# A change to a kernel

A Trainium2 kernel in Tile for eight cores. Each change is traced through the code before it is run; then its result is given, and at the end why.

## The reference

~~~python
import numpy as np
import jax
import jax.numpy as jnp
def _softmax(x, axis=-1):
    return jax.nn.softmax(x, axis=axis)
def _gelu(x):
    return jax.nn.gelu(x, approximate=True)
def _silu(x):
    return jax.nn.silu(x)
def _sigmoid(x):
    return jax.nn.sigmoid(x)
def _layernorm(x, axis=-1, eps=1e-5):
    m = jnp.mean(x, axis=axis, keepdims=True)
    v = jnp.var(x, axis=axis, keepdims=True)
    return (x - m) / jnp.sqrt(v + eps)
def _scatter_add(tgt, idx, src, axis=0):
    return tgt.at[idx].add(src)
def _segment_sum(src, seg, n):
    return jax.ops.segment_sum(src, seg, n)
kernel_name = 'mk_adj_resnorm_d1_adj_512_9267eb'
def setup_float32(seed: int = 0):
    np.random.seed(seed)
    _w = jnp.asarray
    def _rec_inputs():
        import jax
        import jax.numpy as jnp
        _gk = jax.random.key(0)
        x = -0.0002928 + 1 * jax.random.normal(jax.random.fold_in(_gk, 1), (16, 1024, 512), jnp.float32)
        _w = (1.0 + jnp.arange(1024, dtype=jnp.float32)) ** -0.5
        _w = _w / _w.mean()
        _pij = jnp.clip(0.00390625 * _w[:, None] * _w[None, :], 0.0, 1.0)
        _a = jax.random.uniform(jax.random.fold_in(_gk, 2), (1024, 1024)) < _pij
        _af = _a.astype(jnp.float32)
        adj = _af
        return x, adj
    x, adj = _rec_inputs()
    def _L0_gnn_setup():
        import jax, jax.numpy as jnp
        import numpy as np
        B, N, D, H = (4, 2048, 512, 8)
        HD = D // H
        key = jax.random.key(0)
        ks = jax.random.split(key, 10)
        x = jax.random.normal(ks[0], (B, N, D), dtype=jnp.float32)
        adj = (jax.random.uniform(ks[1], (N, N)) < 0.1).astype(jnp.float32)
        s = 1.0 / np.sqrt(D)
        Wq = jax.random.normal(ks[2], (D, D), dtype=jnp.float32) * s
        Wk = jax.random.normal(ks[3], (D, D), dtype=jnp.float32) * s
        Wv = jax.random.normal(ks[4], (D, D), dtype=jnp.float32) * s
        Wo = jax.random.normal(ks[5], (D, D), dtype=jnp.float32) * s
        bq = jnp.zeros((D,), jnp.float32)
        bk = jnp.zeros((D,), jnp.float32)
        bv = jnp.zeros((D,), jnp.float32)
        bo = jnp.zeros((D,), jnp.float32)
        return {'x': x, 'adj': adj, 'Wq': Wq, 'bq': bq, 'Wk': Wk, 'bk': bk, 'Wv': Wv, 'bv': bv, 'Wo': Wo, 'bo': bo}
    _L0_gnn_all = _L0_gnn_setup()
    _L0_gnn_in = {k: v for k, v in _L0_gnn_all.items() if k in ('Wq', 'bq', 'Wk', 'bk', 'Wv', 'bv', 'Wo', 'bo', )}
    del _L0_gnn_all
    return {
        "x": x,
        "adj": adj,
        "L0_gnn_Wq": _L0_gnn_in["Wq"],
        "L0_gnn_bq": _L0_gnn_in["bq"],
        "L0_gnn_Wk": _L0_gnn_in["Wk"],
        "L0_gnn_bk": _L0_gnn_in["bk"],
        "L0_gnn_Wv": _L0_gnn_in["Wv"],
        "L0_gnn_bv": _L0_gnn_in["bv"],
        "L0_gnn_Wo": _L0_gnn_in["Wo"],
        "L0_gnn_bo": _L0_gnn_in["bo"],
    }
def reference_float32(x, adj, L0_gnn_Wq, L0_gnn_bq, L0_gnn_Wk, L0_gnn_bk, L0_gnn_Wv, L0_gnn_bv, L0_gnn_Wo, L0_gnn_bo):
    import jax
    import jax.numpy as jnp
    def _L0_gnn_ref(x, adj, Wq, bq, Wk, bk, Wv, bv, Wo, bo):
        import jax, jax.numpy as jnp
        import numpy as np
        B, N, D, H = (4, 2048, 512, 8)
        HD = D // H
        b, n, d = x.shape
        q = (x @ Wq + bq).reshape(b, n, H, HD)
        k = (x @ Wk + bk).reshape(b, n, H, HD)
        v = (x @ Wv + bv).reshape(b, n, H, HD)
        scores = jnp.einsum('bqhd,bkhd->bhqk', q, k) / jnp.sqrt(jnp.float32(HD))
        scores = scores + (1.0 - adj)[None, None, :, :] * -1000000000.0
        attn = jax.nn.softmax(scores, axis=-1)
        out = jnp.einsum('bhqk,bkhd->bqhd', attn, v).reshape(b, n, d)
        return out @ Wo + bo
    x = _layernorm(x + _L0_gnn_ref(x, adj, L0_gnn_Wq, L0_gnn_bq, L0_gnn_Wk, L0_gnn_bk, L0_gnn_Wv, L0_gnn_bv, L0_gnn_Wo, L0_gnn_bo), axis=-1)
    return x
def setup_inputs():
    return {k: jnp.asarray(v).astype(jnp.bfloat16) for k, v in setup_float32(0).items()}
def reference(**inputs):
    out = reference_float32(**{k: v.astype(jnp.float32) for k, v in inputs.items()})
    return jax.tree.map(lambda v: v.astype(jnp.bfloat16), out)
~~~

## The kernel

This version passes the check below.

~~~python
import concourse.bass as bass
import concourse.tile as tile
from concourse import mybir
from concourse.kernels.custom_comms.operand import get_peer_info
from concourse.libnrt import PhysicalAddress, logical_to_physical_core_id
from contextlib import ExitStack
BF = mybir.dt.bfloat16
F32 = mybir.dt.float32
ALU = mybir.AluOpType
AF = mybir.ActivationFunctionType
ET = mybir.EngineType
N, D, H, HD = 1024, 512, 8, 64
NB = 2
KT = N // 128
BIG = 3.0e38
TINY = 1.0e-30
EPS = 1e-5
CHUNKS = ((512, 512), (512, 256, 128, 128))
PT_BUFS = 10
SB0 = 12
ON_ACT = [(1, 4), (1, 5), (1, 6), (1, 7)]
BUFS = {"m": 2, "s": 3, "pt": PT_BUFS}
LEAD0, LEAD1, V0, VLEAD, VSTEP, BKEY, OKEY, OSTEP = 1.5, 2.5, .2, 4, .5, 2, 2, .6
GROUPS = [(0, 1), (2, 3), (4, 5), (6, 7), (8, 9), (10,), (11,), (12,), (13,), (14,), (15,)]
def input_shard_spec():
    return {"x": (("core_a", "core_b", "hbm"), None, None)}
AT_X = {(0, 0): 4.1, (0, 1): 7.9, (1, 0): 21.0, (1, 1): 23.0}
AT_W = {"K0": 4.9, "Q0": 5.7, "K": 14.4, "Q": 15.6, "V": 9.6, "O": 26.0}
AT_M = (13.2, 19.5)
SMIN, SHUN, HOR = 3, 3, -1
def stages(chunks):
    return [(b, p, sum(qs[:i]), qn) for b, qs in enumerate(chunks) for i, qn in enumerate(qs) for p in range(H // 2)]
def plan_tasks():
    tasks = {}
    def add(name, eng, dur, deps, key, alloc=None, free=None, at=0.0, lag=0.0):
        tasks[name] = dict(eng=eng, dur=dur, deps=list(deps), key=key, alloc=alloc, free=free, at=at, lag=lag)
    STAGES = stages(CHUNKS)
    first = {}
    for s, (b, p, q0, qn) in enumerate(STAGES):
        for k in (("K", b, p), ("Q", b, p, q0 // 512), ("V", b)):
            first.setdefault(k, s)
    for (k, b, *a), s in first.items():
        early = s - (LEAD1 if b else LEAD0)
        if k in "KQ":
            for h in range(2) if k == "K" else a[1:]:
                nm = (k, b, a[0], h)
                at = max(AT_X[(b, h)], AT_W[k if a[0] else k + "0"])
                add(nm, "PE", 1.05, [], early + (.1 * h if k == "K" else .05), alloc="m", at=at)
                add((k + "e", *nm[1:]), "DVE", .66, [nm], s, free="m", at=6.3)
        else:
            for kt in range(KT):
                add(("V", b, kt), "PE", 1.05, [], V0 + .1 * kt if s == 0 else s - VLEAD + VSTEP * kt, alloc="m",
                    at=max(AT_X[(b, kt // 4)], AT_W["V"]))
                add(("Ve", b, kt), "ACT", .478, [("V", b, kt)], s, free="m")
    for h in range(2):
        add(("MP", h), "DVE", 1.135, [], 0, at=AT_M[h])
    add(("B", 0), "PE", 1.05, [], BKEY, alloc="m", at=AT_W["O"])
    add(("Be", 0), "DVE", .6, [("B", 0)], 0, free="m")
    add(("B", 1), "PE", .27, [("Be", 0)], BKEY, alloc="m")
    add(("Be", 1), "DVE", .6, [("B", 1)], 0, free="m")
    for i in range(4):
        add(("P", i), "POOL", 4.0, [("Be", 1)], i, at=AT_W["O"] + 7)
    need = {}
    for s, (b, p, q0, qn) in enumerate(STAGES):
        nu, nk = qn // 64, 512 // qn
        for u in range(nu):
            halves = {kt // 4 for kt in range(u * nk, u * nk + nk)}
            add(("S", s, u), "PE", .263, [("Ke", b, p, h) for h in halves] + [("Qe", b, p, q0 // 512)], s, alloc="s")
            add(("X", s, u), "ACT", .904, [("S", s, u)], s + .5, alloc="pt" if u % 2 == 0 else None, free="s")
            if u % 2:
                add(("M", s, u // 2), "DVE", 1.135 if qn == 512 else 1.2,
                    [("X", s, u - 1), ("X", s, u), ("MP", q0 // 512)], s + .5)
        parts = max(1, qn // 256)
        per = qn // 128 // parts
        for part in range(parts):
            add(("AV", s, part), "PE", .54 * per, [("M", s, i) for i in range(nu // 2)] + [("Ve", b, kt) for kt in range(KT)],
                s + 1, alloc="m", free="pt" if part == parts - 1 else None)
            add(("N", s, part), "DVE", .25 + .15 * per, [("AV", s, part)], s, free="m")
            for j in range(per):
                need.setdefault((b, q0 // 128 + part * per + j), []).append((s, q0 // 128, ("N", s, part)))
    for (b, qt), d in need.items():
        s, qt0, _ = max(d)
        key = s + OKEY + OSTEP * (qt - qt0)
        add(("T", b, qt), "PE", .27, [n for _, _, n in d], key, alloc="m")
        add(("Te", b, qt), "ACT", .48, [("T", b, qt)], 0, free="m")
        add(("O", b, qt), "PE", 1.05, [("Te", b, qt), ("P", 2 * b + qt // 4)], key + .01, alloc="m")
        add(("Y", b, qt), "DVE", .6, [("O", b, qt)], 0, free="m")
        add(("L", b, qt), "DVE", .75, [("Y", b, qt)], 0)
        done = ("L", b, qt)
        if (b, qt) in ON_ACT:
            done = ("Z", b, qt)
            add(done, "ACT", .48, [("L", b, qt)], 0, lag=1.0)
        add(("G", b, qt), "DMA", 4.0, [done], 8 * b + qt, lag=3.5 if done[0] == "Z" else 7.0)
    return tasks
def plan_order(tasks, bufs, lat=.13, switch=.11, log=None):
    users, waits, ready = {}, {}, {}
    pend = {"PE": set(), "ACT": set(), "DVE": set(), "POOL": set(), "DMA": set()}
    for n, t in tasks.items():
        waits[n] = len(t["deps"])
        ready[n] = t["at"]
        for d in t["deps"]:
            users.setdefault(d, []).append(n)
        if not t["deps"]:
            pend[t["eng"]].add(n)
    units = [n[1:] for n in tasks if n[0] == "S"]
    s_next = x_next = 0
    clock = {e: 0.0 for e in pend}
    count = {k: 0 for k in bufs}
    freed = {k: {} for k in bufs}
    slot = {}
    rows = False
    order = []
    def free_at(tag, ahead=0):
        i = count[tag] + ahead - bufs[tag]
        return 0.0 if i < 0 else freed[tag].get(i)
    while len(order) < len(tasks):
        best = None
        for e in pend:
            cands = []
            for n in pend[e]:
                if n[0] == "S" and n[1:] != units[s_next] or n[0] == "X" and n[1:] != units[x_next]:
                    continue
                st = max(clock[e], ready[n])
                if tasks[n]["alloc"]:
                    at = free_at(tasks[n]["alloc"])
                    if at is None:
                        continue
                    st = max(st, at)
                cands.append((st, n))
            if cands:
                st = min(c[0] for c in cands)
                if best is None or st < best[0]:
                    best = (st, e, sorted((tasks[n]["key"], n) for t, n in cands if t <= st + 1e-9))
        st, e, now = best
        name = now[0][1]
        if e == "PE":
            sc = [n for _, n in now if n[0] == "S"]
            rest = [n for _, n in now if n[0] != "S"]
            if rest:
                name = rest[0]
            if sc:
                nfree = 0
                while nfree < bufs["s"]:
                    at = free_at("s", nfree)
                    if at is None or at > st:
                        break
                    nfree += 1
                if rows or nfree >= SMIN or not rest or nfree and nfree >= SHUN and clock["ACT"] <= st + HOR:
                    name = sc[0]
        t = tasks[name]
        end = st + t["dur"]
        if e == "PE" and (name[0] == "S") != rows:
            rows = not rows
            end += switch
        clock[e] = end
        order.append(name)
        if log is not None:
            log.append((st, end, e, name))
        pend[e].discard(name)
        s_next = min(s_next + (name[0] == "S"), len(units) - 1)
        x_next = min(x_next + (name[0] == "X"), len(units) - 1)
        if t["alloc"]:
            slot[(t["alloc"], name)] = count[t["alloc"]]
            count[t["alloc"]] += 1
        if t["free"] == "pt":
            for d in t["deps"]:
                if d[0] == "M":
                    freed["pt"][slot[("pt", ("X", d[1], 2 * d[2]))]] = end + lat
        elif t["free"]:
            freed[t["free"]][slot[(t["free"], t["deps"][0])]] = end + lat
        for d in users.get(name, []):
            waits[d] -= 1
            ready[d] = max(ready[d], end + tasks[d]["lag"] + (lat if tasks[d]["eng"] != e else 0.0))
            if waits[d] == 0:
                pend[tasks[d]["eng"]].add(d)
    return order
def kernel(tc: tile.TileContext, ins: dict, outs: list) -> None:
    nc = tc.nc
    out = outs[0]
    x = ins["x"]
    stage_dram = nc.dram_tensor("stage_dram", [SB0, 8, 128, D], BF, kind="Internal")
    groups = [list(range(8))]
    pid = nc.sync.partition_id()
    STAGES = stages(CHUNKS)
    order = plan_order(plan_tasks(), BUFS)
    with ExitStack() as es:
        P = lambda **k: es.enter_context(tc.tile_pool(**k))
        const = P(name="const", bufs=1)
        work = P(name="work", bufs=3)
        pp = P(name="pp", bufs=PT_BUFS)
        sps = P(name="sps", bufs=3, space=bass.MemoryType.PSUM)
        mps = P(name="mps", bufs=2, space=bass.MemoryType.PSUM)
        W = {n: const.tile([128, 4, D], BF, name=n) for n in ("Wv", "Wo")}
        W0 = {n: const.tile([128, 4, 128], BF, name=n + "0") for n in ("Wk", "Wq")}
        W1 = {n: const.tile([128, 4, D - 128], BF, name=n + "1") for n in ("Wk", "Wq")}
        xT = [const.tile([128, 4, N], BF, name=f"xT{b}") for b in range(NB)]
        xb = [const.tile([128, KT, D], BF, name=f"xb{b}") for b in range(NB)]
        mask = const.tile([128, KT, N], BF, name="mask")
        bqk = [const.tile([128, 4], BF, name=f"bqk{i}") for i in range(3)]
        bo_r = const.tile([1, D], BF, name="bo_r")
        ident = const.tile([128, 128], BF, name="ident")
        ones_r = const.tile([1, 128], BF, name="ones_r")
        warm = const.tile([128, 512], BF, name="warm")
        def wload(eng, t, n, c0=0, c1=D):
            eng.dma_start(out=t[:], in_=ins["L0_gnn_" + n][:, c0:c1].rearrange("(c p) n -> p c n", p=128))
        def tload(dst, src, hh):
            nc.sync.dma_start_transpose(out=dst[:, :, hh * 512:(hh + 1) * 512], in_=src[hh * 512:(hh + 1) * 512, :])
        def bload(eng, i, n):
            with nc.allow_non_contiguous_dma(reason="bias columns"):
                eng.dma_start(out=bqk[i][:], in_=ins["L0_gnn_" + n][:].rearrange("(c p) -> p c", p=128))
        nc.gpsimd.memset(warm[:], 0.0)
        tload(xT[0], x[0, :, :], 0)
        wload(nc.scalar, W0["Wk"], "Wk", 0, 128)
        wload(nc.scalar, W0["Wq"], "Wq", 0, 128)
        bload(nc.scalar, 0, "bq")
        bload(nc.scalar, 1, "bk")
        tload(xT[0], x[0, :, :], 1)
        wload(nc.sync, W["Wv"], "Wv")
        tload(mask, ins["adj"], 0)
        wload(nc.sync, W1["Wk"], "Wk", 128, D)
        wload(nc.sync, W1["Wq"], "Wq", 128, D)
        tload(mask, ins["adj"], 1)
        tload(xT[1], x[1, :, :], 0)
        tload(xT[1], x[1, :, :], 1)
        wload(nc.sync, W["Wo"], "Wo")
        bload(nc.sync, 2, "bv")
        nc.sync.dma_start(out=bo_r[:], in_=ins["L0_gnn_bo"][:].unsqueeze(0))
        for b in range(NB):
            for hh in range(2):
                nc.sync.dma_start(out=xb[b][:, hh * 4:hh * 4 + 4, :],
                                  in_=x[b, hh * 512:hh * 512 + 512, :].rearrange("(t p) d -> p t d", p=128))
        bqk_f = const.tile([128, 2, 4], F32, name="bqk_f")
        nc.gpsimd.memset(ones_r[:], 1.0)
        mhalf = const.tile([128, 1], F32, name="mhalf")
        nc.gpsimd.memset(mhalf[:], -0.5)
        nc.gpsimd.memset(ident[:], 0.0)
        nc.gpsimd.affine_select(out=ident[:], in_=ident[:], pattern=[[-1, 128]], compare_op=ALU.not_equal,
                                fill=1.0, base=0, channel_multiplier=1)
        V = [const.tile([128, KT, H, 65], BF, name=f"V{b}") for b in range(NB)]
        for b in range(NB):
            nc.gpsimd.memset(V[b][:, :, :, 64:65], 1.0)
        rz_all = const.tile([128, NB, KT, H], F32, name="rz_all")
        qT, kT, attn = {}, {}, {}
        arrive = const.tile([128, 16 - SB0, 8, D], BF, name="arrive")
        cB = const.tile([128, D], BF, name="cB")
        crow = const.tile([1, D], BF, name="crow")
        held = {}
        def bank(name):
            held[name] = t = mps.tile([128, 512], F32, name="m", tag="m")
            return t
        def do_MP(hh):
            nc.vector.tensor_scalar(mask[:, :, hh * 512:(hh + 1) * 512], mask[:, :, hh * 512:(hh + 1) * 512],
                                    BIG, TINY, op0=ALU.mult, op1=ALU.max)
        def proj(w, name, b, p, h):
            store, tag = (kT, "kT") if w == "Wk" else (qT, "qT")
            if (b, p) not in store:
                store[(b, p)] = work.tile([128, N], BF, name=tag, tag=tag, bufs=5)
            ps = bank(name)
            for c in range(4):
                nc.tensor.matmul(ps[:], lhsT=(W0[w][:, c, :] if p == 0 else W1[w][:, c, (p - 1) * 128:p * 128]), rhs=xT[b][:, c, h * 512:(h + 1) * 512],
                                 start=c == 0, stop=c == 3)
        def do_K(b, p, h):
            proj("Wk", ("K", b, p, h), b, p, h)
        def do_Q(b, p, h):
            proj("Wq", ("Q", b, p, h), b, p, h)
        def do_Ke(b, p, h):
            nc.vector.tensor_scalar(kT[(b, p)][:, h * 512:(h + 1) * 512], held.pop(("K", b, p, h))[:],
                                    bqk_f[:, 1, p:p + 1], None, op0=ALU.add)
        def do_Qe(b, p, h):
            nc.vector.tensor_scalar(qT[(b, p)][:, h * 512:(h + 1) * 512], held.pop(("Q", b, p, h))[:],
                                    bqk_f[:, 0, p:p + 1], None, op0=ALU.add)
        def do_V(b, kt):
            ps = bank(("V", b, kt))
            for c in range(4):
                nc.tensor.matmul(ps[:], lhsT=xT[b][:, c, kt * 128:(kt + 1) * 128], rhs=W["Wv"][:, c, :],
                                 start=c == 0, stop=c == 3)
        def do_Ve(b, kt):
            nc.scalar.activation(V[b][:, kt, :, 0:64], held.pop(("V", b, kt))[:].rearrange("p (h d) -> p h d", h=H), AF.Copy)
        def do_B(i):
            ps = bank(("B", i))
            if i == 0:
                for c in range(4):
                    nc.tensor.matmul(ps[0:1, :], lhsT=bqk[2][:, c:c + 1], rhs=W["Wo"][:, c, :], start=c == 0, stop=c == 3)
            else:
                nc.tensor.matmul(ps[:], lhsT=ones_r[:], rhs=crow[:], start=True, stop=True)
        def do_Be(i):
            ps = held.pop(("B", i))
            if i == 0:
                nc.vector.tensor_tensor(crow[:], ps[0:1, :], bo_r[:], op=ALU.add)
            else:
                nc.vector.tensor_copy(cB[:], ps[:])
        def do_P(i):
            xs = xb[i // 2][:, i % 2 * 4:i % 2 * 4 + 4, :]
            nc.gpsimd.tensor_tensor(xs, xs, cB[:].unsqueeze(1).to_broadcast([128, 4, D]), op=ALU.add)
        ptiles = {}
        def do_S(s, u):
            b, p, q0, qn = STAGES[s]
            held[("S", s, u)] = ps = sps.tile([128, 2, 512], F32, name="s", tag="s")
            nk = 512 // qn
            for i in range(nk):
                kt = u * nk + i
                for h in range(2):
                    nc.tensor.matmul(ps[:, h, i * qn:(i + 1) * qn],
                                     lhsT=kT[(b, p)][h * 64:(h + 1) * 64, kt * 128:(kt + 1) * 128],
                                     rhs=qT[(b, p)][h * 64:(h + 1) * 64, q0:q0 + qn], start=True, stop=True)
        def do_X(s, u):
            if u % 2 == 0:
                ptiles[(s, u // 2)] = pp.tile([128, 2, 2, 512], BF, name="pt", tag="pt")
            nc.scalar.activation(ptiles[(s, u // 2)][:, u % 2, :, :], held.pop(("S", s, u))[:], AF.Exp, scale=0.125)
        def do_M(s, up):
            b, p, q0, qn = STAGES[s]
            pt = ptiles[(s, up)]
            if qn == 512:
                m = mask[:, 2 * up:2 * up + 2, q0:q0 + 512].unsqueeze(2).to_broadcast([128, 2, 2, 512])
                nc.vector.tensor_tensor(pt[:], pt[:], m, op=ALU.min)
            else:
                nk = 512 // qn
                for i in range(2):
                    kt = (2 * up + i) * nk
                    m = mask[:, kt:kt + nk, q0:q0 + qn].unsqueeze(1).to_broadcast([128, 2, nk, qn])
                    v = pt[:, i, :, :].rearrange("p h (k q) -> p h k q", k=nk)
                    nc.vector.tensor_tensor(v, v, m, op=ALU.min)
        def do_AV(s, part):
            b, p, q0, qn = STAGES[s]
            held[("AV", s, part)] = ps = mps.tile([128, 2, 2, 65], F32, name="m", tag="m")
            nk = 512 // qn
            for j in range(min(2, qn // 128)):
                q = (part * 2 + j) * 128
                for h in range(2):
                    for kt in range(KT):
                        u, i = kt // nk, kt % nk
                        nc.tensor.matmul(ps[:, j, h, :], lhsT=ptiles[(s, u // 2)][:, u % 2, h, i * qn + q:i * qn + q + 128],
                                         rhs=V[b][:, kt, 2 * p + h, :], start=kt == 0, stop=kt == KT - 1)
        def do_N(s, part):
            b, p, q0, qn = STAGES[s]
            ps = held.pop(("AV", s, part))
            qt = q0 // 128 + part * 2
            if (b, qt // 2) not in attn:
                attn[(b, qt // 2)] = work.tile([128, 2, D], BF, name="attn", tag="attn", bufs=6)
            nj = min(2, qn // 128)
            rz = rz_all[:, b, qt:qt + nj, 2 * p:2 * p + 2]
            nc.vector.reciprocal(rz, ps[:, 0:nj, :, 64])
            at = attn[(b, qt // 2)][:, qt % 2:qt % 2 + nj, p * 128:(p + 1) * 128]
            nc.vector.tensor_tensor(at.rearrange("p j (h d) -> p j h d", h=2),
                                    ps[:, 0:nj, :, 0:64], rz.unsqueeze(3).to_broadcast([128, nj, 2, 64]), op=ALU.mult)
        def do_T(b, qt):
            held[("T", b, qt)] = tp = mps.tile([128, 4, 128], BF, name="m", tag="m")
            for p in range(4):
                nc.tensor.transpose(tp[:, p, :], attn[(b, qt // 2)][:, qt % 2, p * 128:(p + 1) * 128], ident[:])
        def do_Te(b, qt):
            held[("aT", b, qt)] = aT = work.tile([128, 4, 128], BF, name="aT", tag="aT", bufs=3)
            nc.scalar.activation(aT[:], held.pop(("T", b, qt))[:], AF.Copy)
        def do_O(b, qt):
            aT = held.pop(("aT", b, qt))
            ps = bank(("O", b, qt))
            for p in range(4):
                nc.tensor.matmul(ps[:], lhsT=aT[:, p, :], rhs=W["Wo"][:, p, :], start=p == 0, stop=p == 3)
        def do_Y(b, qt):
            held[("Y", b, qt)] = y = work.tile([128, D], F32, name="y", tag="y", bufs=4)
            nc.vector.tensor_tensor(y[:], held.pop(("O", b, qt))[:], xb[b][:, qt, :], op=ALU.add)
        with tc.collective(replica_groups=groups, shared_outs=[stage_dram[:, :, :, :], arrive[:]], sems=len(GROUPS)) as cc:
            def do_L(b, qt):
                y = held.pop(("Y", b, qt))
                st = work.tile([128, 6], F32, name="st", tag="st")
                nc.vector.bn_stats(st[:], y[:])
                mv = work.tile([128, 2], F32, name="mv", tag="mv")
                nc.vector.bn_aggr(mv[:], st[:])
                rs = work.tile([128, 3], F32, name="rs", tag="rs")
                nc.gpsimd.tensor_scalar_add(rs[:, 1:2], mv[:, 1:2], EPS)
                nc.gpsimd.tensor_tensor(rs[:, 0:1], rs[:, 1:2], mhalf[:], op=ALU.pow)
                o = work.tile([128, D], BF, name="o", tag="o", bufs=4)
                if (b, qt) in ON_ACT:
                    nc.gpsimd.tensor_scalar(rs[:, 2:3], mv[:, 0:1], rs[:, 0:1], -1.0, op0=ALU.mult, op1=ALU.mult)
                    held[("L", b, qt)] = (y, rs, o)
                else:
                    nc.gpsimd.tensor_scalar(o[:], y[:], mv[:, 0:1], rs[:, 0:1], op0=ALU.subtract, op1=ALU.mult)
                    send(b * 8 + qt, o)
            def do_Z(b, qt):
                y, rs, o = held.pop(("L", b, qt))
                nc.scalar.activation(o[:], y[:], AF.Identity, scale=rs[:, 0:1], bias=rs[:, 2:3])
                send(b * 8 + qt, o)
            def send(i, o):
                b, t = i // 8, i % 8
                gi = [k for k, g in enumerate(GROUPS) if i in g][0]
                nc.sync.dma_start(out=out[b, t * 128:(t + 1) * 128, :], in_=o[:], cond=pid == 0)
                for arm in tc.SwitchCoreId([ET.Pool], n=256):
                    r = arm.logical % 8
                    phys0 = logical_to_physical_core_id(arm.logical - r, arm.node_id_4)
                    dst = PhysicalAddress.from_phys(phys0, node_id=arm.node_id_4)
                    if r:
                        info = get_peer_info(arm.pa, dst)
                        to = stage_dram[i, r, :, :] if i < SB0 else arrive[:, i - SB0, r, :]
                        cc.remote_dma(to, o[:], remote_sem=cc.sems[gi], pid=info.peer_pid,
                                      routing_id=info.peer_routing_id, dma_engine_mask=info.peer_dma_mask)
                    else:
                        if i == 0:
                            cc.wait_entry_barrier(synchronizes=[stage_dram[:, :, :, :], arrive[:]])
                        if i == GROUPS[gi][-1]:
                            tot = 0
                            for rr in range(1, 8):
                                src = PhysicalAddress.from_phys(
                                    logical_to_physical_core_id(arm.logical + rr, arm.node_id_4), node_id=arm.node_id_4)
                                tot += bin(get_peer_info(src, arm.pa).peer_dma_mask).count("1")
                            g = GROUPS[gi]
                            cc.wait_inc(cc.sems[gi], len(g) * tot, acquire=[
                                stage_dram[g[0]:g[-1] + 1, :, :, :] if i < SB0 else arrive[:, g[0] - SB0:g[-1] - SB0 + 1, :, :]])
                if i == GROUPS[gi][-1]:
                    for ii in GROUPS[gi]:
                        t = ii % 8
                        dst = out[:, t * 128:(t + 1) * 128, :].rearrange("(r b) p d -> b p r d", b=2)[b][:, 1:8, :]
                        src = (stage_dram[ii, 1:8, :, :].rearrange("r p d -> p r d") if ii < SB0 else arrive[:, ii - SB0, 1:8, :])
                        nc.sync.dma_start(out=dst, in_=src, cond=pid == 0)
            with tc.manual_schedule(engines={ET.PE, ET.Activation, ET.DVE}):
                wps = mps.tile([128, 512], F32, name="m", tag="m")
                for i in range(8):
                    nc.tensor.matmul(wps[:], lhsT=warm[:, 0:128], rhs=warm[:], start=True, stop=True)
                for i in range(2):
                    nc.vector.tensor_copy(bqk_f[:, i, :], bqk[i][:])
                do = {k[3:]: f for k, f in locals().items() if k.startswith("do_")}
                for name in order:
                    if name[0] in do:
                        do[name[0]](*name[1:])
~~~

## The check

Each version is built for the chip and then run in the instruction-level simulator with its race detector on. The run must end, and the outputs must be finite and agree with the reference within bounds. A version can fail by a data race, a semaphore race, a deadlock, NaN or inf, wrong values, a read of memory that it has not written, or a refusal by the build. The simulator fills memory that was never written with NaN and refuses most reads of bytes that still belong to an earlier tile. Tile gives a tile its slot at its first write; tiles of one tag take their slots in the order in which the code first writes them, while other ready work may be reordered; a deadlock over slots is found when the kernel is built.

## Change 1, to the kernel above

~~~diff
--- before.py
+++ after.py
@@ -15,6 +15,7 @@
 BIG = 3.0e38
 TINY = 1.0e-30
 EPS = 1e-5
+RZ_MIN, RZ_MAX = 1.0e-30, 1.0e20
 CHUNKS = ((512, 512), (512, 256, 128, 128))
 PT_BUFS = 10
 SB0 = 12
@@ -90,6 +91,8 @@
         if (b, qt) in ON_ACT:
             done = ("Z", b, qt)
             add(done, "ACT", .48, [("L", b, qt)], 0, lag=1.0)
+        if (b, qt) == (NB - 1, KT - 1):
+            add(("F",), "DVE", .7, [n for _, _, n in d], 60)
         add(("G", b, qt), "DMA", 4.0, [done], 8 * b + qt, lag=3.5 if done[0] == "Z" else 7.0)
     return tasks
 def plan_order(tasks, bufs, lat=.13, switch=.11, log=None):
@@ -179,6 +182,7 @@
     out = outs[0]
     x = ins["x"]
     stage_dram = nc.dram_tensor("stage_dram", [SB0, 8, 128, D], BF, kind="Internal")
+    redo_dram = nc.dram_tensor("redo_dram", [8, 128, 16, D], BF, kind="Internal")
     groups = [list(range(8))]
     pid = nc.sync.partition_id()
     STAGES = stages(CHUNKS)
@@ -187,9 +191,10 @@
         P = lambda **k: es.enter_context(tc.tile_pool(**k))
         const = P(name="const", bufs=1)
         work = P(name="work", bufs=3)
-        pp = P(name="pp", bufs=PT_BUFS)
-        sps = P(name="sps", bufs=3, space=bass.MemoryType.PSUM)
-        mps = P(name="mps", bufs=2, space=bass.MemoryType.PSUM)
+        main = es.enter_context(ExitStack())
+        pp = main.enter_context(tc.tile_pool(name="pp", bufs=PT_BUFS))
+        sps = main.enter_context(tc.tile_pool(name="sps", bufs=3, space=bass.MemoryType.PSUM))
+        mps = main.enter_context(tc.tile_pool(name="mps", bufs=2, space=bass.MemoryType.PSUM))
         W = {n: const.tile([128, 4, D], BF, name=n) for n in ("Wv", "Wo")}
         W0 = {n: const.tile([128, 4, 128], BF, name=n + "0") for n in ("Wk", "Wq")}
         W1 = {n: const.tile([128, 4, D - 128], BF, name=n + "1") for n in ("Wk", "Wq")}
@@ -229,6 +234,16 @@
             for hh in range(2):
                 nc.sync.dma_start(out=xb[b][:, hh * 4:hh * 4 + 4, :],
                                   in_=x[b, hh * 512:hh * 512 + 512, :].rearrange("(t p) d -> p t d", p=128))
+        lim = const.tile([128, KT], F32, name="lim")
+        ones_c = const.tile([128, 1], BF, name="ones_c")
+        nc.gpsimd.memset(ones_c[:], 1.0)
+        for t in range(KT):
+            arow = work.tile([128, N], BF, name="arow", tag="arow", bufs=1)
+            nc.sync.dma_start(out=arow[:], in_=ins["adj"][t * 128:(t + 1) * 128, :])
+            w = N // 2
+            while w:
+                nc.gpsimd.tensor_tensor(arow[:, 0:w] if w > 1 else lim[:, t:t + 1], arow[:, 0:w], arow[:, w:2 * w], op=ALU.add)
+                w //= 2
         bqk_f = const.tile([128, 2, 4], F32, name="bqk_f")
         nc.gpsimd.memset(ones_r[:], 1.0)
         mhalf = const.tile([128, 1], F32, name="mhalf")
@@ -243,6 +258,8 @@
         qT, kT, attn = {}, {}, {}
         arrive = const.tile([128, 16 - SB0, 8, D], BF, name="arrive")
         cB = const.tile([128, D], BF, name="cB")
+        safe = const.tile([128, 2], F32, name="safe")
+        safe8 = const.tile([128, 8, 2], F32, name="safe8")
         crow = const.tile([1, D], BF, name="crow")
         held = {}
         def bank(name):
@@ -358,7 +375,8 @@
         def do_Y(b, qt):
             held[("Y", b, qt)] = y = work.tile([128, D], F32, name="y", tag="y", bufs=4)
             nc.vector.tensor_tensor(y[:], held.pop(("O", b, qt))[:], xb[b][:, qt, :], op=ALU.add)
-        with tc.collective(replica_groups=groups, shared_outs=[stage_dram[:, :, :, :], arrive[:]], sems=len(GROUPS)) as cc:
+        with tc.collective(replica_groups=groups, shared_outs=[stage_dram[:, :, :, :], arrive[:], safe8[:], redo_dram[:, :, :, :]],
+                           sems=len(GROUPS) + 2) as cc:
             def do_L(b, qt):
                 y = held.pop(("Y", b, qt))
                 st = work.tile([128, 6], F32, name="st", tag="st")
@@ -379,6 +397,18 @@
                 y, rs, o = held.pop(("L", b, qt))
                 nc.scalar.activation(o[:], y[:], AF.Identity, scale=rs[:, 0:1], bias=rs[:, 2:3])
                 send(b * 8 + qt, o)
+            def do_F():
+                nc.vector.tensor_scalar(lim[:], lim[:], 1.0, -BIG, op0=ALU.min, op1=ALU.mult)
+                nc.vector.tensor_scalar(lim[:], lim[:], BIG, RZ_MAX, op0=ALU.add, op1=ALU.max)
+                ok = work.tile([128, NB, KT, H], F32, name="ok", bufs=1)
+                nc.vector.tensor_tensor(ok[:], rz_all[:], lim[:].unsqueeze(1).unsqueeze(3).to_broadcast([128, NB, KT, H]),
+                                        op=ALU.is_le)
+                nc.vector.scalar_tensor_tensor(ok[:], rz_all[:], RZ_MIN, ok[:], op0=ALU.is_ge, op1=ALU.mult)
+                okf = ok[:].rearrange("p b t h -> p (b t h)")
+                nc.vector.tensor_reduce(safe[:, 0:1], okf, axis=mybir.AxisListType.X, op=ALU.min)
+                nc.vector.tensor_copy(safe[:, 1:2], safe[:, 0:1])
+                cc.remote_dma_broadcast_einops(safe8[:], safe[:], remote_sem=cc.sems[len(GROUPS)], repeat="R p f -> S p R f")
+                cc.wait_inc(cc.sems[len(GROUPS)], 16, acquire=[safe8[:]])
             def send(i, o):
                 b, t = i // 8, i % 8
                 gi = [k for k, g in enumerate(GROUPS) if i in g][0]
@@ -410,6 +440,103 @@
                         dst = out[:, t * 128:(t + 1) * 128, :].rearrange("(r b) p d -> b p r d", b=2)[b][:, 1:8, :]
                         src = (stage_dram[ii, 1:8, :, :].rearrange("r p d -> p r d") if ii < SB0 else arrive[:, ii - SB0, 1:8, :])
                         nc.sync.dma_start(out=dst, in_=src, cond=pid == 0)
+            def redo():
+                with ExitStack() as rs:
+                    R = lambda **k: rs.enter_context(tc.tile_pool(**k))
+                    sb = R(name="redo_sb", bufs=2)
+                    wide = R(name="redo_wide", bufs=2, space=bass.MemoryType.PSUM)
+                    mid = R(name="redo_mid", bufs=2, space=bass.MemoryType.PSUM)
+                    fin = mask[:].rearrange("p (b t) (u d) -> p b (t u) d", b=NB, u=2)
+                    for b in range(NB):
+                        at = sb.tile([128, KT, D], BF, name="at", tag="at", bufs=1)
+                        for p in range(H // 2):
+                            kq = []
+                            for w, i in (("Wk", 1), ("Wq", 0)):
+                                t = sb.tile([128, N], BF, name=w, tag=w, bufs=1)
+                                for h in range(2):
+                                    ps = mid.tile([128, 512], F32, name="o", tag="o")
+                                    for c in range(4):
+                                        nc.tensor.matmul(ps[:], lhsT=(W0[w][:, c, :] if p == 0 else
+                                                                      W1[w][:, c, (p - 1) * 128:p * 128]),
+                                                         rhs=xT[b][:, c, h * 512:(h + 1) * 512], start=c == 0, stop=c == 3)
+                                    nc.vector.tensor_scalar(t[:, h * 512:(h + 1) * 512], ps[:], bqk_f[:, i, p:p + 1], None,
+                                                            op0=ALU.add)
+                                kq.append(t)
+                            for qt in range(KT):
+                                arow = sb.tile([128, N], BF, name="arow", tag="arow")
+                                nc.sync.dma_start(out=arow[:], in_=ins["adj"][qt * 128:(qt + 1) * 128, :])
+                                pen = sb.tile([128, N], F32, name="pen", tag="pen", bufs=1)
+                                nc.vector.tensor_scalar(pen[:], arow[:], -1.0, 1.0e9, op0=ALU.add, op1=ALU.mult)
+                                for h in range(2):
+                                    ps = wide.tile([128, N], F32, name="sc", tag="sc")
+                                    for c in range(2):
+                                        nc.tensor.matmul(ps[:, c * 512:(c + 1) * 512],
+                                                         lhsT=kq[1][h * 64:(h + 1) * 64, qt * 128:(qt + 1) * 128],
+                                                         rhs=kq[0][h * 64:(h + 1) * 64, c * 512:(c + 1) * 512],
+                                                         start=True, stop=True)
+                                    sc = sb.tile([128, N], F32, name="sc", tag="sc", bufs=1)
+                                    nc.vector.scalar_tensor_tensor(sc[:], ps[:], 0.125, pen[:], op0=ALU.mult, op1=ALU.add)
+                                    st = sb.tile([128, 4], F32, name="st", tag="st")
+                                    nc.vector.tensor_reduce(st[:, 0:1], sc[:], axis=mybir.AxisListType.X, op=ALU.max)
+                                    nc.vector.tensor_scalar(sc[:], sc[:], st[:, 0:1], None, op0=ALU.subtract)
+                                    ex = sb.tile([128, N], BF, name="ex", tag="ex", bufs=1)
+                                    nc.scalar.activation(ex[:], sc[:], AF.Exp, accum_out=st[:, 1:2])
+                                    nc.vector.reciprocal(st[:, 2:3], st[:, 1:2])
+                                    tp = mid.tile([128, KT, 128], BF, name="tp", tag="tp", bufs=1)
+                                    for kt in range(KT):
+                                        nc.tensor.transpose(tp[:, kt, :], ex[:, kt * 128:(kt + 1) * 128], ident[:])
+                                    eT = sb.tile([128, KT, 128], BF, name="eT", tag="eT", bufs=1)
+                                    nc.vector.tensor_copy(eT[:], tp[:])
+                                    av = mid.tile([128, 512], F32, name="o", tag="o")
+                                    for kt in range(KT):
+                                        nc.tensor.matmul(av[:, 0:64], lhsT=eT[:, kt, :], rhs=V[b][:, kt, 2 * p + h, 0:64],
+                                                         start=kt == 0, stop=kt == KT - 1)
+                                    nc.vector.tensor_scalar(at[:, qt, (2 * p + h) * 64:(2 * p + h + 1) * 64], av[:, 0:64],
+                                                            st[:, 2:3], None, op0=ALU.mult)
+                        for qt in range(KT):
+                            tp = mid.tile([128, KT, 128], BF, name="tp", tag="tp", bufs=1)
+                            for c in range(4):
+                                nc.tensor.transpose(tp[:, c, :], at[:, qt, c * 128:(c + 1) * 128], ident[:])
+                            aT = sb.tile([128, 4, 128], BF, name="aT", tag="aT")
+                            nc.vector.tensor_copy(aT[:], tp[:, 0:4, :])
+                            ps = mid.tile([128, 512], F32, name="o", tag="o")
+                            for c in range(4):
+                                nc.tensor.matmul(ps[:], lhsT=aT[:, c, :], rhs=W["Wo"][:, c, :], start=c == 0, stop=c == 3)
+                            y = sb.tile([128, D], F32, name="y", tag="y", bufs=1)
+                            nc.vector.tensor_tensor(y[:], ps[:], xb[b][:, qt, :], op=ALU.add)
+                            bs = sb.tile([128, 6], F32, name="bs", tag="bs")
+                            nc.vector.bn_stats(bs[:], y[:])
+                            mv = sb.tile([128, 4], F32, name="mv", tag="mv")
+                            nc.vector.bn_aggr(mv[:, 0:2], bs[:])
+                            nc.gpsimd.tensor_scalar_add(mv[:, 2:3], mv[:, 1:2], EPS)
+                            nc.gpsimd.tensor_tensor(mv[:, 3:4], mv[:, 2:3], mhalf[:], op=ALU.pow)
+                            nc.vector.tensor_scalar(fin[:, b, qt, :], y[:], mv[:, 0:1], mv[:, 3:4], op0=ALU.subtract,
+                                                    op1=ALU.mult)
+                    flat = mask[:].rearrange("p k (u d) -> p (k u) d", u=2)
+                    for b in range(NB):
+                        nc.sync.dma_start(out=out[b, :, :].rearrange("(t p) d -> p t d", p=128),
+                                          in_=flat[:, b * KT:(b + 1) * KT, :], cond=pid == 0)
+                    for arm in tc.SwitchCoreId([ET.Pool], n=256):
+                        r = arm.logical % 8
+                        home = PhysicalAddress.from_phys(logical_to_physical_core_id(arm.logical - r, arm.node_id_4),
+                                                         node_id=arm.node_id_4)
+                        if r:
+                            info = get_peer_info(arm.pa, home)
+                            cc.remote_dma(redo_dram[r, :, :, :], flat, remote_sem=cc.sems[len(GROUPS) + 1],
+                                          pid=info.peer_pid, routing_id=info.peer_routing_id,
+                                          dma_engine_mask=info.peer_dma_mask)
+                        else:
+                            tot = 0
+                            for rr in range(1, 8):
+                                src = PhysicalAddress.from_phys(
+                                    logical_to_physical_core_id(arm.logical + rr, arm.node_id_4), node_id=arm.node_id_4)
+                                tot += bin(get_peer_info(src, arm.pa).peer_dma_mask).count("1")
+                            cc.wait_entry_barrier(synchronizes=[redo_dram[:, :, :, :]])
+                            cc.wait_inc(cc.sems[len(GROUPS) + 1], tot, acquire=[redo_dram[:, :, :, :]])
+                    for r in range(1, 8):
+                        for b in range(NB):
+                            nc.sync.dma_start(out=out[2 * r + b, :, :].rearrange("(t p) d -> p t d", p=128),
+                                              in_=redo_dram[r, :, b * KT:(b + 1) * KT, :], cond=pid == 0)
             with tc.manual_schedule(engines={ET.PE, ET.Activation, ET.DVE}):
                 wps = mps.tile([128, 512], F32, name="m", tag="m")
                 for i in range(8):
@@ -420,3 +547,13 @@
                 for name in order:
                     if name[0] in do:
                         do[name[0]](*name[1:])
+                s1 = work.tile([128, 1], BF, name="s1", bufs=1)
+                nc.vector.tensor_reduce(s1[:], safe8[:].rearrange("p r f -> p (r f)"), axis=mybir.AxisListType.X, op=ALU.min)
+                ps = mps.tile([128, 512], F32, name="m", tag="m")
+                nc.tensor.matmul(ps[0:1, 0:1], lhsT=s1[:], rhs=ones_c[:], start=True, stop=True)
+                nbad = work.tile([1, 1], mybir.dt.int32, name="nbad", bufs=1)
+                nc.vector.tensor_scalar(nbad[:], ps[0:1, 0:1], -1.0, 128.0, op0=ALU.mult, op1=ALU.add)
+            main.close()
+            bad = nc.values_load(nbad[0:1, 0:1], min_val=0, max_val=128)
+            with tc.If(bad > 0):
+                redo()
~~~

### Trace

1. Hunks in order.
- Constants `RZ_MIN, RZ_MAX`.
- A DVE task `("F",)`, key 60, depending on the N tasks of tile (1,7).
- DRAM `redo_dram` [8,128,16,512].
- `pp`, `sps` and `mps` move to an inner stack `main`.
- `lim`, `ones_c`, `arow` (tag `arow`, one slot), and eight trips of Pool row sums of adj.
- Tiles `safe`, `safe8`; two more shared outs, two more semaphores.
- `do_F`: DVE checks, a broadcast on `sems[11]`, a wait for 16.
- `redo()`: new pools, a second computation, remote DMA on `sems[12]`.
- Tail: `s1`, a matmul, `nbad`, `main.close()`, `values_load`, `tc.If`.

2. SBUF space, because the kernel is nearly full. Bytes per partition, small tiles padded to 32.
- const, old: Wv and Wo 8192; W0 2048; W1 6144; xT 16384; xb 16384; mask 16384; V 2·8·8·65·2 = 16640; arrive 32768; bo_r, cB, crow and warm 4096; ident and ones_r 512; rz_all 512; bqk, bqk_f and mhalf 160. Sum 120224.
- work, old: kT and qT 20480; attn 12288; aT 3072; y 8192; o 4096; st, mv, rs 288. Sum 48416.
- pp: 10·4096 = 40960. Old total 209600.
- New: arow 2048, ok 512, lim 32, ones_c 32, safe 32, safe8 64, s1 32, nbad 32 = 2784. New total 212384.
The Trainium skill's SBUF page gives 224 KiB less a 16 KiB scratch, about 208 KiB. That leaves a few hundred bytes. It fits on the printed numbers, narrowly; any hidden allocation by the collective is not printed.

3. Redo pools. `main.close()` returns pp's 40960 and all eight PSUM banks; `main` was the last pool group entered, so the stack order holds. redo_sb: at 8192, Wk and Wq 4096, arow 4096, pen 4096, sc 4096, ex 2048, eT 2048, aT 2048, y 2048, small ones about 192: about 32960, below 40960. PSUM: `wide` 2·4096 B = 4 banks, `o` 2 banks, `tp` 8·128·2 = 2048 B = 1 bank. Seven of eight.

4. Row sums. Trip t=0: the DMA fills arow; w=512 adds columns 0–511 and 512–1023 in place; w=256 and so on down to w=1, which writes `lim[:, 0:1]`. Ten Pool instructions. In and out coincide exactly, and the halves do not overlap. Trip 1 reuses the single slot: its DMA must wait for the ten adds of trip 0, which wait on nothing later. Trip 7 writes column 7, so all eight columns exist. Does bf16 rounding spoil the count? Only zero against at least one matters, and sums of non-negative integers keep that distinction. Pool reads SBUF only. Does this delay `V`'s ones or `ident` for ever? Those memsets are independent of the row sums; not stuck.

5. `F` in the plan. `nm` tuples sort against `("F",)` by letter, and the loop `do[name[0]](*name[1:])` calls `do_F()`. Stages: 8 for b=0, 16 for b=1, numbers 0–23. Tile (1,7) is in the last chunk, stages 20–23, so its four N tasks gate F. Could some earlier N land after F on DVE? X runs strictly in unit order, AV keys are s+1, N keys are at most 23 against 60; earlier N tasks become ready sooner and win ties. All `rz_all[:, b, qt, 2p:2p+2]` slices are therefore written first: b=0 by 512-wide stages in two parts, b=1 by widths 512, 256, 128, 128.

6. Values in F. For a row with neighbours, lim = 1, then −3e38, then +BIG = 0, max 1e20. For an isolated row, 0·−BIG = −0, +BIG = 3e38. Can healthy data trip the test? An isolated row sums 1024·1e-30, about 1e-27, so rz is about 1e27 ≤ 3e38. A connected row has an exp of ordinary size, so rz lies well within 1e-30 to 1e20. Indices agree: lim[p,t] is row 128t+p, rz_all[p,b,qt,h] is query 128qt+p. No infinity arises: −3e38 is finite in fp32. Every flag is 1.

7. Broadcast. `safe` column 0 comes from the reduce, column 1 from the copy, both before the send. `safe8` is [128,8,2], and `repeat="R p f -> S p R f"` fits one [128,2] block per sender. The wait is 16 over eight senders, two increments each if the call splits so. The body of `remote_dma_broadcast_einops` is not printed, so this count cannot be verified; the duplicated second column is consistent with two pieces per sender. `sems[11]` is used nowhere else, so no other increment can meet that wait.

8. Can the F wait lock up? Each core's broadcast depends on its own DVE and earlier Pool work. Core 0's group waits need peers' sends of tiles issued before them. All cores run one program order, so no core needs something a peer issues after its own F wait. `wait_inc(... acquire=[safe8[:]])` is the line that orders the later read.

9. Tail. s1 = min of 16 flags = 1 (bf16 exact). The output is bf16 from a `min`, not a sum, so no accumulation loses precision; whether the builder objects is not printed. `ps[0:1,0:1]` = 128 by a bf16×bf16 matmul into a fresh `m` tile; `ones_c` was memset. nbad = −128+128 = 0, an int32 within 0..128. Every core sees the same 16 flags, so all branch alike and none waits alone on `sems[12]`.

10. Redo is built though not taken. `fin` merges (t u) with strides 1024 and 512, legal; `flat` is [128,16,512], matching `redo_dram[r]`. Transposes write bf16 tiles, one PSUM tensor input per DVE instruction (`ps` with `pen`, `ps` with `xb`), Pool touches only `mv`. The quadrants of `kq` slices start at 0 or 64 on both operands. Nothing illegal appears.

11. Weighing. No certain fault is found. The riskiest new access is the DVE read of `safe8`, closed by `cc.wait_inc(cc.sems[len(GROUPS)], 16, acquire=[safe8[:]])`. The remaining doubt is the margin of a few hundred bytes and the unseen increment count. The forecast is that the version builds, skips the redo branch and gives the old output.

Verdict before the run: it passes the check (chance of passing: 71 in 100).

### Result

The version passed the check.

## Why change 1 passed

A near version produced NaN or inf:

~~~text
concourse.bass_interp.WorkerFailure: Worker process crashed during simulation: 2 (exit code 1), 3 (exit code 1), 4 (exit code 1), 5 (exit code 1), 6 (exit code 1), 7 (exit code 1), 8 (exit code 1)
Worker 2 raised bass_rust.NonfiniteError: lim_150 has 823 nonfinite elements, 80.37109375%
(The other workers' errors are in this exception's `raised`, and on stderr.)
~~~

From that version to this one:

~~~diff
--- before.py
+++ after.py
@@ -399,6 +399,6 @@
                 send(b * 8 + qt, o)
             def do_F():
-                nc.vector.tensor_scalar(lim[:], lim[:], -BIG, BIG, op0=ALU.mult, op1=ALU.add)
-                nc.vector.tensor_scalar(lim[:], lim[:], RZ_MAX, None, op0=ALU.max)
+                nc.vector.tensor_scalar(lim[:], lim[:], 1.0, -BIG, op0=ALU.min, op1=ALU.mult)
+                nc.vector.tensor_scalar(lim[:], lim[:], BIG, RZ_MAX, op0=ALU.add, op1=ALU.max)
                 ok = work.tile([128, NB, KT, H], F32, name="ok", bufs=1)
                 nc.vector.tensor_tensor(ok[:], rz_all[:], lim[:].unsqueeze(1).unsqueeze(3).to_broadcast([128, NB, KT, H]),
~~~

The place most likely to break is the limit in `do_F`. `lim` holds each row's neighbour count: the last halving step adds down to `lim[:, t:t + 1]`. The passing line `nc.vector.tensor_scalar(lim[:], lim[:], 1.0, -BIG, op0=ALU.min, op1=ALU.mult)` clamps the count to 0 or 1 before multiplying, so the product is −0 or −3e38, both finite in fp32. Adding BIG then gives 3e38 or 0, and `max` with `RZ_MAX` leaves 3e38 or 1e20.

The near version multiplied the raw count: `-BIG, BIG, op0=ALU.mult, op1=ALU.add`. For a count of 2 the product is −6e38, beyond fp32's largest value of about 3.4e38, so −inf is written to `lim`. The following `max` would have turned that into 1e20, but the message reports nonfinite elements in `lim_150`; the row sums are finite and the `max` leaves none, so only that first write can have made them. It names 823 of 128·8 = 1024 elements, 80.37%; by the arithmetic these are the rows with two or more neighbours, leaving 201 with none or one.

The deciding rule is fp32 range, taken from the code's constants, together with the simulator's nonfinite refusal, taken from the message. `safe8` is kept right by its count of 16: eight senders, each adding 2 to every receiver.

On a chip. No chip run of this version is shown, and a pass in the simulator leaves that open.

The trace in hindsight. The forecast was right, and step 6 decided it: "No infinity arises: −3e38 is finite in fp32" is the fact the near version lacks.

Step 8 is false in "no core needs something a peer issues after its own F wait". `F` needs only the N tasks, so the peers' send of tile 15, which core 0's last group counts, likely follows `do_F` (order not run). This is harmless because `wait_inc` by default holds no engine.

Step 10 is false in "Pool touches only `mv`"; it also reads `mhalf`, in SBUF.

Step 7 guessed the split; a `repeat=` push adds 2 per sender, giving 16. The pass settles the narrow SBUF margin and the bf16 `min` for this build. The redo branch was built; by step 6's values `nbad` is 0, so it was not taken, and the pass says nothing of its results.

To carry over. When a count or sum is multiplied by a near-maximal fp32 constant, check the largest value the factor can take, and that the clamp stands before the multiply; a later `max` does not save a stored infinity from the simulator.
